# A change to a kernel

A Trainium2 kernel in raw Bass. Each change is traced through the code before it is run; then its result is given, and at the end why.

## The inputs

From the reference program:

~~~python
kernel_name = 'mk_gnn_preln_d1_gnn_r64_739004'
_drawn_inputs = setup_inputs
def setup_inputs(seed: int=0):
    np.random.seed(seed)
    _w = jnp.asarray
    def _rec_inputs():
        import jax
        import jax.numpy as jnp
        _gk = jax.random.key(seed)
        x = -0.000202 + 1 * jax.random.normal(jax.random.fold_in(_gk, 1), (100000, 128), jnp.float32)
        _s = jax.random.randint(jax.random.fold_in(_gk, 2), (25000,), 0, 100000, jnp.int32)
        _d = jax.random.randint(jax.random.fold_in(_gk, 3), (25000,), 0, 100000, jnp.int32)
        _loop = jnp.arange(100000, dtype=jnp.int32)
        src = jnp.concatenate([_s, _d, _loop])
        dst = jnp.concatenate([_d, _s, _loop])
        _o = jnp.argsort(dst, stable=True)
        src = src[_o]
        dst = dst[_o]
        return (x, src, dst)
    x, src, dst = _rec_inputs()
    def _L0_gnn_setup():
        import jax, jax.numpy as jnp
        import numpy as np
        N_NODES = 50000
        N_EDGES = 12500
        D_IN, D_HID, D_OUT = (128, 256, 128)
        key = jax.random.key(seed)
        ks = jax.random.split(key, 12)
        s = lambda k, fi, fo: jax.random.normal(k, (fi, fo), jnp.float32) * (1.0 / np.sqrt(fi))
        return {'features': jax.random.normal(ks[0], (N_NODES, D_IN), jnp.float32), 'ws0': s(ks[1], D_IN, D_HID), 'wn0': s(ks[2], D_IN, D_HID), 'b0': jnp.zeros((D_HID,), jnp.float32), 'ws1': s(ks[3], D_HID, D_HID), 'wn1': s(ks[4], D_HID, D_HID), 'b1': jnp.zeros((D_HID,), jnp.float32), 'ws2': s(ks[5], D_HID, D_OUT), 'wn2': s(ks[6], D_HID, D_OUT), 'b2': jnp.zeros((D_OUT,), jnp.float32), 'src': jax.random.randint(ks[7], (N_EDGES,), 0, N_NODES, jnp.int32), 'dst': jax.random.randint(ks[8], (N_EDGES,), 0, N_NODES, jnp.int32)}
    _L0_gnn_all = _L0_gnn_setup()
    _L0_gnn_in = {k: v for k, v in _L0_gnn_all.items() if k in ('ws0', 'wn0', 'b0', 'ws1', 'wn1', 'b1', 'ws2', 'wn2', 'b2')}
    del _L0_gnn_all
    return {'x': x, 'src': src, 'dst': dst, 'L0_gnn_ws0': _L0_gnn_in['ws0'], 'L0_gnn_wn0': _L0_gnn_in['wn0'], 'L0_gnn_b0': _L0_gnn_in['b0'], 'L0_gnn_ws1': _L0_gnn_in['ws1'], 'L0_gnn_wn1': _L0_gnn_in['wn1'], 'L0_gnn_b1': _L0_gnn_in['b1'], 'L0_gnn_ws2': _L0_gnn_in['ws2'], 'L0_gnn_wn2': _L0_gnn_in['wn2'], 'L0_gnn_b2': _L0_gnn_in['b2']}
def setup_inputs(seed=0):
    import zlib
    import numpy as np
    out = dict(_drawn_inputs(seed))
    spreads = {'L0_gnn_b0': (0.0, 0.1), 'L0_gnn_b1': (0.0, 0.1), 'L0_gnn_b2': (0.0, 0.1)}
    factors = {}
    for name, (base, spread) in spreads.items():
        noise = np.random.default_rng([zlib.crc32(name.encode()), seed]).standard_normal(out[name].shape)
        drawn = base * np.exp(spread * noise) if base else spread * noise
        out[name] = jnp.asarray(drawn.astype(out[name].dtype))
    for name, factor in factors.items():
        out[name] = (out[name] * factor).astype(out[name].dtype)
    return out
~~~

## The kernel

This version passes the check below. Parts that the changes do not touch are left out, as marked.

~~~python
import concourse.bass as bass
from concourse import mybir
from contextlib import ExitStack
FP32 = mybir.dt.float32
FP32R = mybir.dt.float32r
I32 = mybir.dt.int32
ALU = mybir.AluOpType
ACT = mybir.ActivationFunctionType
AX = mybir.AxisListType
P = 128
N_NODES = 100000
N_EDGES = 150000
D = 128
H = 256
PAIR = 2 * P
SLOTS = 4
PAIRS = -(-N_NODES // (PAIR * SLOTS)) * SLOTS
TILES = 2 * PAIRS
N_PAD = TILES * P
GROUP = 4 * P
GROUPS = N_PAD // GROUP
CHUNKS = 7
TP = TILES // CHUNKS
ROW = 120
ROWS = N_EDGES // ROW
WROWS = 3
WIN = WROWS * ROW
EP = 125
EW = N_EDGES // EP
SENTINEL = 1 << 20
EPS = 1e-5
NORM_SLOTS = 7
NORM_BEFORE_KEYS = 3
NORM_AFTER_KEYS = NORM_BEFORE_KEYS + P // 8
L1_SPLIT = 1
LAYER_MEM = 5 * CHUNKS * WIN
class Step:
    def __init__(self, use, slot, total, looped, slots):
        self.use, self.slot, self.total, self.looped, self.slots = use, slot, total, looped, slots
        self.n = use * slots + slot if not looped or slot else use * slots
        self.half = slot % 2
    def back(self, lag):
        at = self.slot - lag
        rounds = at // self.slots
        return Step(self.use + rounds if rounds else self.use, at % self.slots, self.total, self.looped, self.slots)
    def live(self):
        return self.looped or 0 <= self.n < self.total
    def has(self, earlier):
        return self.looped or self.n >= earlier
def peeled(step, first, last, total, slots=SLOTS):
    for n in range(first, last):
        step(Step(n // slots, n % slots, total, False, slots))
def looped(eng, step, first_use, last_use, total, slots=SLOTS):
    with eng.Fori(first_use, last_use) as i:
        for slot in range(slots):
            step(Step(i, slot, total, True, slots))
def pipeline(eng, step, total, lag, rounds=2, slots=SLOTS):
    assert lag < rounds * slots and total % slots == 0
    peeled(step, 0, rounds * slots, total, slots)
    looped(eng, step, rounds, total // slots, total, slots)
    peeled(step, total, total + lag, total, slots)
def build(nc, x, src, dst, ws0, wn0, b0, ws1, wn1, b1, ws2, wn2, b2, out):
    h0_dram = nc.dram_tensor("h0_rows", [N_PAD, D], FP32).ap()
    p_dram = nc.dram_tensor("p_rows", [N_PAD, H], FP32).ap()
    q_dram = nc.dram_tensor("q_rows", [N_PAD, H], FP32).ap()
    z_dram = nc.dram_tensor("z_rows", [N_PAD, D], FP32).ap()
    h0_sums = nc.dram_tensor("h0_sums", [N_PAD, D], FP32).ap()
    p_sums = nc.dram_tensor("p_sums", [N_PAD, H], FP32).ap()
    z_sums = nc.dram_tensor("z_sums", [N_PAD, D], FP32).ap()
    y_dram = nc.dram_tensor("y_rows", [N_PAD, D], FP32).ap()
    samples_dram = nc.dram_tensor("dst_samples", [EP, EW // ROW], FP32).ap()
    degree_dram = nc.dram_tensor("general_degrees", [N_PAD, 1], FP32).ap()
# ... lines 73 to 76 left out
    with ExitStack() as ctx:
        def sb(name, shape, dt=FP32):
            return ctx.enter_context(nc.sbuf_tensor(name, shape, dt))
        def sem(name):
            return ctx.enter_context(nc.semaphore(name))
        def sems(name, n=SLOTS):
            return [sem(f"{name}{i}") for i in range(n)]
# ... lines 84 to 93 left out
        b0_col = sb("b0_col", [P, 2])
        b1_rows = sb("b1_rows", [P, H])
        b2_rows = sb("b2_rows", [P, D])
        slot_index = sb("slot_index", [P, TILES], I32)
# ... lines 98 to 104 left out
        taken = [0]
        def part(a, b):
            at = taken[0]
            taken[0] += a * b
            assert taken[0] <= LAYER_MEM
            return layer_mem[:, at:at + a * b].rearrange("p (a b) -> p a b", a=a)
# ... lines 111 to 130 left out
        nodes_in = sb("nodes_in", [TP, CHUNKS])
        top8 = sb("top8", [TP, CHUNKS, 8])
        keys = sb("keys", [TP, CHUNKS, P])
        keys_t = sb("keys_t", [P, TILES])
        empty_t = sb("empty_t", [P, TILES])
        key_i = sb("key_i", [P, TILES], I32)
        node_i = sb("node_i", [P, TILES], I32)
        faults = sb("faults", [P, 8])
        fault_sum = sb("fault_sum", [P, 1])
        loaded_rows = [sb(f"loaded_rows{i}", [P, 2 * H]) for i in range(SLOTS)]
        stored_rows = [sb(f"stored_rows{i}", [P, 2 * H]) for i in range(SLOTS)]
        norm_rows = [t[:, :].rearrange("p (j f) -> p j f", j=4) for t in (loaded_rows + stored_rows)[:NORM_SLOTS]]
        stats = [sb(f"stats{i}", [P, 4, 6]) for i in range(NORM_SLOTS)]
        moments = [sb(f"moments{i}", [P, 4, 2]) for i in range(NORM_SLOTS)]
        std = [sb(f"std{i}", [P, 4]) for i in range(NORM_SLOTS)]
        rstd = [sb(f"rstd{i}", [P, 4]) for i in range(NORM_SLOTS)]
        shift = [sb(f"shift{i}", [P, 4]) for i in range(NORM_SLOTS)]
        own = [t[:, :].rearrange("p (j f) -> p j f", j=2) for t in loaded_rows]
        nbr = [part(2, H) for i in range(SLOTS)]
        nbr_hi = [sb(f"nbr_hi{i}", [P, 2, H], FP32R) for i in range(2)]
        nbr_lo = [sb(f"nbr_lo{i}", [P, 2, H], FP32R) for i in range(2)]
        gather_at = [sb(f"gather_at{i}", [P, 2], I32) for i in range(SLOTS)]
        select = [sb(f"select{i}", [P, 2, P], FP32R) for i in range(2)]
        degree = [sb(f"degree{i}", [P, 2]) for i in range(2)]
        own_scaled = [part(2, D) for i in range(2)]
        agg = [part(2, H) for i in range(2)]
        cat_hi = [sb(f"cat_hi{i}", [P, 2, PAIR], FP32R) for i in range(2)]
        cat_lo = [sb(f"cat_lo{i}", [P, 2, PAIR], FP32R) for i in range(2)]
        h1 = [part(2, PAIR) for i in range(2)]
        hid_hi = [sb(f"hid_hi{i}", [P, 2, PAIR], FP32R) for i in range(2)]
        hid_lo = [sb(f"hid_lo{i}", [P, 2, PAIR], FP32R) for i in range(2)]
        p_out = [t[:, :].rearrange("p (j f) -> p j f", j=2) for t in stored_rows]
        q_out = [part(2, H) for i in range(SLOTS)]
        q_rest = [part(2, H) for i in range(2)]
        z_out = [part(2, D) for i in range(SLOTS)]
        y_out = [part(2, D) for i in range(SLOTS)]
        x_in = [part(2, D) for i in range(SLOTS)]
        distance = [part(2, P) for i in range(2)]
        y_plus_sums = [part(2, D) for i in range(2)]
        x_plus_b2 = [part(2, D) for i in range(2)]
        src_all = win_src_mem[0:EP, 0:EW]
        ge_base = keys_t
        ge_taken = [0]
        def ge_part(rows, width):
            at = ge_taken[0]
            ge_taken[0] += width
            assert ge_taken[0] <= CHUNKS * WIN
            return wf_key_mem[0:rows, at:at + width]
        zero_rows = ge_part(P, 4 * H)
        ge_dst_b = ge_part(EP, EP)
        ge_same = ge_part(EP, EP)
        ge_before = ge_part(EP, EP)
        ge_mask = ge_part(EP, EP)
        ge_msg = ge_part(EP, H)
        ge_cur = ge_part(EP, H)
        ge_new = ge_part(EP, H)
        ge_src = sb("ge_src", [EP, 1], I32)
        ge_at = sb("ge_at", [EP, 1], I32)
        ge_put_at = sb("ge_put_at", [EP, 1], I32)
        ge_dst = sb("ge_dst", [EP, 1])
        ge_dup = sb("ge_dup", [EP, 1])
        ge_count = sb("ge_count", [EP, 1])
        ge_deg = sb("ge_deg", [EP, 1])
        ge_deg_new = sb("ge_deg_new", [EP, 1])
        ps = {k: [ctx.enter_context(nc.psum_tensor(f"ps_{k}{i}", [P, 512], FP32)) for i in range(2)]
              for k in ("agg", "turn", "hid", "out")}
        w_loaded, bias_loaded = sem("w_loaded"), sem("bias_loaded")
# ... lines 198 to 206 left out
        nbr_cleared = sem("nbr_cleared")
        x_loaded, stats_done, moments_ready = sems("x_loaded", NORM_SLOTS), sem("stats_done"), sem("moments_ready")
        std_ready, recip_done, norm_ready = sem("std_ready"), sem("recip_done"), sem("norm_ready")
        h0_ready, h0_stored = sem("h0_ready"), sems("h0_stored", NORM_SLOTS)
        class Layer:
            def __init__(self, n):
                self.own_loaded = sems(f"own_loaded_{n}_")
                self.index_copied = sem(f"index_copied_{n}")
                self.gathered = sems(f"gathered_{n}_")
                self.selected = sem(f"selected_{n}")
                if n == 1:
                    self.distance_made = sem("distance_made")
                self.summed = sem(f"summed_{n}")
                self.rows_ready = sem(f"rows_ready_{n}")
                self.stored = sems(f"stored_{n}_")
                if n < 2:
                    self.nbr_hi_ready = sem(f"nbr_hi_ready_{n}")
                    self.nbr_split = sem(f"nbr_split_{n}")
                    self.agg_ready = sem(f"agg_ready_{n}")
                    self.turned = sem(f"turned_{n}")
                    self.hi_ready = sem(f"turned_hi_ready_{n}")
                    self.lo_ready = sem(f"turned_lo_ready_{n}")
                    self.dense_done = sem(f"dense_done_{n}")
                if n == 0:
                    self.own_scaled = sem("own_scaled_done")
                    self.degree_done = sem("degree_done")
                    self.recip_done = sem("inv_degree_done")
                    self.scale_ready = sem("scale_ready")
                    self.hid_done = sem("hid_done")
                    self.h1_made = sem("h1_made")
                    self.h1_hi_ready = sem("h1_hi_ready")
                    self.h1_lo_ready = sem("h1_lo_ready")
                    self.p_ready = sem("p_ready")
                    self.q_rest_ready = sem("q_rest_ready")
                if n == 1:
                    self.z_ready = sem("z_ready")
                if n == 2:
                    self.x_loaded = sems("x_in_loaded")
                    self.y_added = sem("y_added")
        sp_may_load = sem("sp_may_load")
        pool_may_go = sem("pool_may_go")
        L0, L1, L2 = Layer(0), Layer(1), Layer(2)
        ge_loaded, ge_zeroed = sem("ge_loaded"), sem("ge_zeroed")
        ge_dve, ge_spread, ge_turned, ge_index = sem("ge_dve"), sem("ge_spread"), sem("ge_turned"), sem("ge_index")
        ge_fetched, ge_summed, ge_new_ready, ge_put = (
            sems("ge_fetched", 3), sem("ge_summed"), sem("ge_new_ready"), sems("ge_put", 3))
        ge_zero_made, ge_base_loaded, ge_index_set = sem("ge_zero_made"), sem("ge_base_loaded"), sem("ge_index_set")
        ge_cleared = sem("ge_cleared")
        ge_nodes_set = sem("ge_nodes_set")
        def pair_rows(table, s):
            return table[bass.ds(s.n * PAIR, PAIR), :].rearrange("(j p) f -> p j f", p=P)
        def group_rows(table, s):
            return table[bass.ds(s.n * GROUP, GROUP), :].rearrange("(p j) f -> p j f", p=P)
        def sum_bank(layer, s):
            return (ps["agg"] + ps["hid"])[s.half if layer is L0 else s.slot][:, :]
        def out_bank(j):
            return ps["out"][j][:, :]
        def all_stored(eng, stored, per_slot):
            for one in stored:
                eng.wait_ge(one, per_slot * 16)
        SLOT_USES = PAIRS // SLOTS
        GENERAL = [(h0_dram, h0_sums, D), (p_dram, p_sums, H), (z_dram, z_sums, D)]
        ZERO_ROWS = 4 * P
        block = ctx.enter_context(nc.Block())
        @block.sync
        def _(sp):
            sp.dma_start(dst_all[:, :], dst_flat).then_inc(dst_loaded, 16)
# ... lines 274 to 281 left out
            sp.dma_start(weights[:, W2:W2 + 2, D:2 * D], ws2.rearrange("(k p) n -> p k n", p=P)).then_inc(w_loaded, 16)
            for rows, b in ((b1_rows, b1), (b2_rows, b2)):
                sp.dma_start(rows[:, :], b.rearrange("(a n) -> a n", a=1).to_broadcast([P, b.shape[0]])
                             ).then_inc(bias_loaded, 16)
# ... lines 286 to 290 left out
            def load_x(s):
                if not s.live():
                    return
                if s.has(NORM_SLOTS):
                    sp.wait_ge(h0_stored[s.slot], s.use * 16)
                    sp.sem_inc(sp_may_load, 1)
                sp.dma_start(norm_rows[s.slot][:, :, :], group_rows(x, s)).then_inc(x_loaded[s.slot], 16)
            pipeline(sp, load_x, GROUPS, 0, slots=NORM_SLOTS)
            def general(pass_no):
                table, sums, width = GENERAL[pass_no]
                with sp.If(sp.value_load(general_flag[0:1, 0:1], min_val=0, max_val=1) != 0):
# ... lines 302 to 308 left out
                    with sp.Fori(0, GROUPS) as i:
                        sp.dma_start(sums[bass.ds(i * ZERO_ROWS, ZERO_ROWS), :]
                                     .rearrange("(p j) f -> p (j f)", p=P),
                                     zero_rows[:, 0:4 * width]).then_inc(ge_zeroed, 16)
# ... lines 313 to 320 left out
            def load_own(layer, table, width, s, freed):
                if not s.live():
                    return
                if s.has(SLOTS):
                    sp.wait_ge(freed, s.back(SLOTS).n + 1)
                    sp.sem_inc(sp_may_load, 1)
                sp.dma_start(own[s.slot][:, :, 0:width], pair_rows(table, s)).then_inc(layer.own_loaded[s.slot], 16)
# ... lines 328 to 330 left out
            pipeline(sp, lambda s: load_own(L0, h0_dram, D, s, L0.turned), PAIRS, 0)
            all_stored(sp, L0.stored, 2 * SLOT_USES)
            general(1)
            def layer1_transfers(s):
                load_own(L1, q_dram, H, s, L1.agg_ready)
                t = s.back(8)
                if t.live():
                    sp.wait_ge(L1.rows_ready, t.n + 1)
                    sp.sem_inc(sp_may_load, 1)
                    sp.dma_start(pair_rows(z_dram, t), z_out[t.slot][:, :, :]).then_inc(L1.stored[t.slot], 16)
                    sp.dma_start(pair_rows(y_dram, t), y_out[t.slot][:, :, :]).then_inc(L1.stored[t.slot], 16)
            pipeline(sp, layer1_transfers, PAIRS, 8, rounds=3)
            all_stored(sp, L1.stored, 2 * SLOT_USES)
            general(2)
            def layer2_loads(s):
                if s.live() and s.has(SLOTS):
                    sp.wait_ge(L2.rows_ready, s.back(SLOTS).n + 1)
                    sp.sem_inc(sp_may_load, 1)
                sp.dma_start(own[s.slot][:, :, 0:D], pair_rows(y_dram, s)).then_inc(L2.own_loaded[s.slot], 16)
                sp.dma_start(x_in[s.slot][:, :, :], pair_rows(x, s)).then_inc(L2.x_loaded[s.slot], 16)
            pipeline(sp, layer2_loads, PAIRS, 0)
            all_stored(sp, L2.stored, SLOT_USES)
        @block.gpsimd
        def _(pool):
# ... lines 355 to 362 left out
            for c in range(CHUNKS):
                for r in range(WROWS):
                    for rows, win in ((dst_rows, win_dst), (src_rows, win_src)):
                        pool.indirect_dma_start(win[:, c, r * ROW:(r + 1) * ROW], None, rows,
                                                bass.IndirectOffsetOnAxis(row_index[:, r, c:c + 1], axis=0),
                                                bounds_check=ROWS - 1, oob_is_err=False).then_inc(win_gathered, 16)
            limit = pool.alloc_register("last_row")
# ... lines 370 to 408 left out
            def gathers(layer, table, width):
                def gather(s):
                    if not s.live():
                        return
                    if s.has(SLOTS):
                        pool.wait_ge(L0.nbr_split if layer is L0 else layer.summed, s.back(SLOTS).n + 1)
                    pool.wait_ge(layer.index_copied, s.n + 1)
                    pool.sem_inc(pool_may_go, 1)
                    for j in range(2):
                        pool.indirect_dma_start(nbr[s.slot][:, j, 0:width], None, table,
                                                bass.IndirectOffsetOnAxis(gather_at[s.slot][:, j:j + 1], axis=0),
                                                bounds_check=last_row, oob_is_err=False
                                                ).then_inc(layer.gathered[s.slot], 16)
                def step(s):
# ... lines 423 to 426 left out
                    if t.live():
                        pool.wait_ge(L0.h1_hi_ready, t.n + 1)
                        if t.has(2):
                            pool.wait_ge(L0.dense_done, t.back(2).n + 1)
                        pool.sem_inc(pool_may_go, 1)
                        pool.tensor_tensor(hid_lo[t.half][:, :, :], h1[t.half][:, :, :],
# ... lines 433 to 438 left out
            def gather_pass(layer, pass_no):
                table, sums, width = GENERAL[pass_no]
                with pool.If(pool.value_load(general_flag[0:1, 0:1], min_val=0, max_val=1) != 0):
                    gathers(layer, sums, width)
                with pool.Else():
                    gathers(layer, table, width)
# ... lines 445 to 461 left out
        def _(act):
# ... lines 463 to 482 left out
            def nbr_hi_part(layer, s, tiles, width):
                if not s.live():
                    return
                act.wait_ge(layer.gathered[s.slot], (s.use + 1) * 32)
                if s.has(2):
                    act.wait_ge(layer.summed, s.back(2).n + 1)
                act.activation(nbr_hi[s.half][:, 0:tiles, 0:width], nbr[s.slot][:, 0:tiles, 0:width], ACT.Copy
                               ).then_inc(layer.nbr_hi_ready, 1)
            def layer0(first):
                nbr_hi_part(L0, first, 2, H)
                s = first.back(2)
                if s.live():
                    act.wait_ge(L0.own_loaded[s.slot], (s.use + 1) * 16)
                    act.wait_ge(L0.scale_ready, s.n + 1)
                    if s.has(2):
# ... lines 498 to 503 left out
                if t.live():
                    act.wait_ge(L0.dense_done, t.n + 1)
                    if t.has(SLOTS):
                        act.wait_ge(L0.stored[t.slot], t.use * 32)
                    for j in range(2):
                        last = act.activation(p_out[t.slot][:, j, :], out_bank(j)[:, 0:H], ACT.Copy)
                    last.then_inc(L0.p_ready, 1)
                t = first.back(3)
                if t.live():
# ... lines 513 to 518 left out
                if u.live():
                    act.wait_ge(L0.rows_ready, u.n + 1)
                    act.dma_start(pair_rows(p_dram, u), p_out[u.slot][:, :, :]).then_inc(L0.stored[u.slot], 16)
                    act.dma_start(pair_rows(q_dram, u), q_out[u.slot][:, :, :]).then_inc(L0.stored[u.slot], 16)
                t = first.back(4)
                if t.live():
# ... lines 525 to 533 left out
            def layer1(first):
# ... lines 535 to 549 left out
                if t.live():
                    act.wait_ge(L1.dense_done, t.n + 1)
                    if t.has(SLOTS):
                        act.wait_ge(L1.stored[t.slot], t.use * 32)
                    act.activation(z_out[t.slot][:, :, :],
                                   ps["out"][t.half][:, :].rearrange("p (j f) -> p j f", j=2)[:, :, 0:D],
                                   ACT.Copy).then_inc(L1.z_ready, 1)
                t = first.back(3)
                if t.live():
                    act.wait_ge(L1.turned, t.n + 1)
                    if t.has(2):
                        act.wait_ge(L1.dense_done, t.back(2).n + 1)
                    act.activation(hid_hi[t.half][:, :, :], ps["turn"][t.half][:, :].rearrange("p (k n) -> p k n", k=2),
                                   ACT.Relu).then_inc(L1.hi_ready, 1)
            pipeline(act, layer1, PAIRS, 5, rounds=3)
            def layer2(s):
                u = s.back(1)
                if u.live():
                    act.wait_ge(L2.rows_ready, u.n + 1)
                    act.dma_start(pair_rows(out, u), y_out[u.slot][:, :, :]).then_inc(L2.stored[u.slot], 16)
            pipeline(act, layer2, PAIRS, 1)
        @block.vector
        def _(dve):
# ... lines 573 to 584 left out
            def own_step(ins):
                done[0] += 1
                ins.then_inc(prep, 1)
                dve.wait_ge(prep, done[0])
# ... lines 589 to 606 left out
            def norm_step(s):
                if s.live():
                    dve.wait_ge(x_loaded[s.slot], (s.use + 1) * 16)
                    for j in range(4):
                        last = dve.bn_stats(stats[s.slot][:, j, :], norm_rows[s.slot][:, j, :])
# ... lines 612 to 624 left out
                if t.live():
                    dve.wait_ge(recip_done, t.n + 1)
                    dve.scalar_tensor_tensor(shift[t.slot][:, :], moments[t.slot][:, :, 0], -1.0, rstd[t.slot][:, :],
                                             op0=ALU.mult, op1=ALU.mult).then_inc(norm_ready, 1)
            peeled(norm_step, 0, 2 * NORM_SLOTS, GROUPS, NORM_SLOTS)
            looped(dve, norm_step, 2, NORM_BEFORE_KEYS, GROUPS, NORM_SLOTS)
# ... lines 631 to 649 left out
            own_step(dve.scalar_tensor_tensor(wf_key[:, :, :], wf_key[:, :, :], 1.0, wf_in[:, :, :],
                                              op0=ALU.add, op1=ALU.mult))
            own_step(dve.tensor_scalar(nodes_in[:, :], tile_base[:, :], -1.0, float(N_NODES), op0=ALU.mult, op1=ALU.add))
            own_step(dve.tensor_scalar(nodes_in[:, :], nodes_in[:, :], 0.0, float(P), op0=ALU.max, op1=ALU.min))
            own_step(dve.tensor_tensor(nodes_in[:, :], nodes_in[:, :], loop_count[:, :], ALU.not_equal))
# ... lines 655 to 658 left out
            with dve.Fori(NORM_BEFORE_KEYS, NORM_AFTER_KEYS) as i:
# ... lines 660 to 663 left out
                dve.wait_ge(prep, r * 2 + (picked + 1))
                dve.tensor_copy(keys[:, :, bass.ds(r * 8, 8)], top8[:, :, :])
                for c in range(CHUNKS):
                    last = dve.match_replace(wf_key[:, c, :], top8[:, c, :], wf_key[:, c, :], 0.0)
# ... lines 668 to 676 left out
            own_step(dve.tensor_copy(keys_t[:, 4 * TP:TILES], ps["turn"][1][:, 0:(CHUNKS - 4) * TP]))
            dve.tensor_scalar(key_i[:, :], keys_t[:, :], -1.0, None, op0=ALU.add)
            own_step(dve.tensor_scalar(empty_t[:, :], keys_t[:, :], 0.0, -float(SENTINEL), op0=ALU.is_equal,
                                       op1=ALU.mult))
            dve.tensor_scalar(slot_index[:, :], key_i[:, :], 7, None, op0=ALU.logical_shift_right)
            own_step(dve.tensor_scalar(node_i[:, :], key_i[:, :], P - 1, None, op0=ALU.bitwise_and))
            own_step(dve.tensor_tensor(slot_node[:, :], node_i[:, :], empty_t[:, :], ALU.add))
            dve.wait_ge(faults_summed, 1)
            own_step(dve.reduce_sum(fault_sum[:, :], ps["out"][0][:, 0:8], AX.X))
# ... lines 686 to 691 left out
            def general(pass_no):
                table, sums, width = GENERAL[pass_no]
                with dve.If(dve.value_load(general_flag[0:1, 0:1], min_val=0, max_val=1) != 0):
# ... lines 695 to 702 left out
                    with dve.Fori(0, EW) as i:
                        def mine(ins):
                            own[0] += 1
                            ins.then_inc(ge_dve, 1)
                            dve.wait_ge(ge_dve, i * steps + (first * steps + own[0]))
                        column = dst_all[:, bass.ds(i, 1)]
                        dve.tensor_copy(ge_src[:, :], src_all[:, bass.ds(i, 1)])
                        dve.tensor_copy(ge_at[:, :], column)
                        mine(dve.tensor_copy(ge_dst[:, :], column))
                        dve.tensor_scalar(ge_dst_b[:, :], iota_row[0:EP, 0:EP], 0.0, ge_dst[:, :], op0=ALU.mult,
                                          op1=ALU.add).then_inc(ge_spread, 1)
                        dve.wait_ge(ge_turned, i + (first + 1))
                        mine(dve.tensor_scalar(ge_same[:, :], ps["hid"][1][0:EP, 0:EP], ge_dst[:, :], None,
                                               op0=ALU.is_equal))
                        dve.reduce_sum(ge_count[:, :], ge_same[:, :], AX.X)
                        mine(dve.tensor_tensor(ge_mask[:, :], ge_same[:, :], ge_before[:, :], ALU.mult))
                        mine(dve.reduce_sum(ge_dup[:, :], ge_mask[:, :], AX.X))
                        mine(dve.tensor_scalar(ge_dup[:, :], ge_dup[:, :], 0.0, float(SENTINEL), op0=ALU.is_gt,
                                               op1=ALU.mult))
                        mine(dve.tensor_tensor(ge_put_at[:, :], ge_dst[:, :], ge_dup[:, :], ALU.add))
                        dve.sem_inc(ge_index, 1)
                        dve.wait_ge(ge_summed, i + (first + 1))
                        fetches = 3 if with_degree else 2
                        dve.wait_ge(ge_fetched[pass_no], i * (16 * fetches) + 16 * fetches)
                        if with_degree:
                            dve.tensor_tensor(ge_deg_new[:, :], ge_deg[:, :], ge_count[:, :], ALU.add)
                        dve.tensor_tensor(ge_new[:, 0:width], ps["hid"][0][0:EP, 0:width], ge_cur[:, 0:width],
                                          ALU.add).then_inc(ge_new_ready, 1)
                        puts = 2 if with_degree else 1
                        dve.wait_ge(ge_put[pass_no], i * (16 * puts) + 16 * puts)
                    if with_degree:
                        dve.wait_ge(ge_base_loaded, 16)
                        dve.wait_ge(ge_index_set, 1)
                        dve.tensor_scalar(base_degree[:, :], ge_base[:, :], 1.0, None, op0=ALU.max)
                        dve.tensor_scalar(slot_node[:, :], ge_base[:, :], 0.0, iota_col[:, :], op0=ALU.mult,
                                          op1=ALU.add).then_inc(ge_nodes_set, 1)
                        dve.wait_ge(ge_nodes_set, 1)
            def copies_index(layer, s):
                if not s.live():
                    return
                if s.has(SLOTS):
                    dve.wait_ge(layer.gathered[s.slot], s.use * 32)
                dve.tensor_copy(gather_at[s.slot][:, :], slot_index[:, bass.ds(s.n * 2, 2)]
                                ).then_inc(layer.index_copied, 1)
            def selects(layer, s):
                if not s.live():
                    return
                if s.has(2):
                    dve.wait_ge(layer.summed, s.back(2).n + 1)
                for j in range(2):
                    last = dve.tensor_scalar(select[s.half][:, j, :], iota_row[:, :],
                                             slot_node[:, bass.ds(s.n * 2 + j, 1)], None, op0=ALU.is_equal)
                last.then_inc(layer.selected, 1)
            def nbr_lo_part(layer, s, tiles, width):
                if not s.live():
                    return
                dve.wait_ge(layer.nbr_hi_ready, s.n + 1)
                if s.has(2):
                    dve.wait_ge(layer.summed, s.back(2).n + 1)
                dve.tensor_tensor(nbr_lo[s.half][:, 0:tiles, 0:width], nbr[s.slot][:, 0:tiles, 0:width],
                                  nbr_hi[s.half][:, 0:tiles, 0:width].bitcast(FP32), ALU.subtract
                                  ).then_inc(layer.nbr_split, 1)
            def means(layer, s, width, added):
                dve.wait_ge(layer.summed, s.n + 1)
                if s.has(2):
                    dve.wait_ge(layer.turned, s.back(2).n + 1)
                for j in range(2):
                    last = dve.scalar_tensor_tensor(agg[s.half][:, j, 0:width],
                                                    sum_bank(layer, s)[:, j * H:j * H + width],
                                                    inv_degree[:, bass.ds(s.n * 2 + j, 1)],
                                                    added[:, j, 0:width], op0=ALU.mult, op1=ALU.add)
                last.then_inc(layer.agg_ready, 1)
            general(0)
            def layer0(first):
                copies_index(L0, first)
                t = first.back(11)
                if t.live():
                    dve.wait_ge(L0.p_ready, t.n + 1)
                    if t.has(SLOTS):
                        dve.wait_ge(L0.stored[t.slot], t.use * 32)
                    if t.has(2):
                        dve.wait_ge(L0.rows_ready, t.back(2).n + 1)
                    for j in range(2):
                        last = dve.scalar_tensor_tensor(q_rest[t.half][:, j, :], p_out[t.slot][:, j, :],
                                                        self_scale[:, bass.ds(t.n * 2 + j, 1)], b1_rows[:, :],
                                                        op0=ALU.mult, op1=ALU.add)
                    last.then_inc(L0.q_rest_ready, 1)
                t = first.back(8)
                if t.live():
                    dve.wait_ge(L0.hi_ready, t.n + 1)
                    if t.has(2):
                        dve.wait_ge(L0.hid_done, t.back(2).n + 1)
                    dve.tensor_tensor(cat_lo[t.half][:, :, :], ps["turn"][t.half][:, :].rearrange("p (k n) -> p k n", k=2),
                                      cat_hi[t.half][:, :, :].bitcast(FP32), ALU.subtract).then_inc(L0.lo_ready, 1)
                selects(L0, first.back(4))
                t = first.back(11)
                if t.live():
                    dve.wait_ge(L0.q_rest_ready, t.n + 1)
                    for j in range(2):
                        last = dve.tensor_tensor(q_out[t.slot][:, j, :], out_bank(j)[:, H:2 * H],
                                                 q_rest[t.half][:, j, :], ALU.add)
                    last.then_inc(L0.rows_ready, 1)
                nbr_lo_part(L0, first.back(4), 2, H)
                s = first.back(5)
                if s.live():
                    dve.wait_ge(L0.summed, s.n + 1)
                    two = bass.ds(s.n * 2, 2)
                    counts = sum_bank(L0, s).rearrange("p (j f) -> p j f", j=2)[:, :, D]
                    dve.scalar_tensor_tensor(degree[s.half][:, :], counts, fast[:, :], base_degree[:, two],
                                             op0=ALU.mult, op1=ALU.add).then_inc(L0.degree_done, 1)
                t = s.back(4)
                if t.live():
                    dve.wait_ge(L0.h1_made, t.n + 1)
                    if t.has(2):
                        dve.wait_ge(L0.dense_done, t.back(2).n + 1)
                    dve.tensor_copy(hid_hi[t.half][:, :, :], h1[t.half][:, :, :]).then_inc(L0.h1_hi_ready, 1)
                if s.live():
                    dve.wait_ge(L0.degree_done, s.n + 1)
                    dve.reciprocal(inv_degree[:, two], degree[s.half][:, :]).then_inc(L0.recip_done, 1)
                if s.live():
                    dve.wait_ge(L0.recip_done, s.n + 1)
                    dve.tensor_scalar(self_scale[:, two], inv_degree[:, two], fast[:, :], None, op0=ALU.mult
                                      ).then_inc(L0.scale_ready, 1)
                t = s.back(1)
                if t.live():
                    dve.wait_ge(L0.own_scaled, t.n + 1)
                    means(L0, t, D, own_scaled[t.half])
            dve.wait_ge(nbr_cleared, 2 * SLOTS)
            dve.wait_ge(bias_loaded, 32)
            pipeline(dve, layer0, PAIRS, 11, rounds=4)
            general(1)
            def layer1(first):
                copies_index(L1, first)
                nbr_lo_part(L1, first.back(4), L1_SPLIT, H)
                s = first.back(5)
                t = s.back(2)
                if t.live():
                    dve.wait_ge(L1.hi_ready, t.n + 1)
                    if t.has(2):
                        dve.wait_ge(L1.dense_done, t.back(2).n + 1)
                    dve.scalar_tensor_tensor(hid_lo[t.half][:, :, :],
                                             ps["turn"][t.half][:, :].rearrange("p (k n) -> p k n", k=2), 0.0,
# ... lines 845 to 847 left out
                if t.live():
                    dve.wait_ge(L1.z_ready, t.n + 1)
                    if t.has(SLOTS):
                        dve.wait_ge(L1.stored[t.slot], t.use * 32)
                    for j in range(2):
                        last = dve.scalar_tensor_tensor(y_out[t.slot][:, j, :], z_out[t.slot][:, j, :],
                                                        self_scale[:, bass.ds(t.n * 2 + j, 1)],
                                                        ps["out"][t.half][:, j * H + D:(j + 1) * H],
                                                        op0=ALU.mult, op1=ALU.add)
                    last.then_inc(L1.rows_ready, 1)
                if s.live():
                    dve.wait_ge(L1.own_loaded[s.slot], (s.use + 1) * 16)
                    means(L1, s, H, own[s.slot])
            pipeline(dve, layer1, PAIRS, 9, rounds=4)
            general(2)
            def layer2(first):
# ... lines 864 to 866 left out
                if s.live():
                    dve.wait_ge(L2.own_loaded[s.slot], (s.use + 1) * 16)
                    dve.wait_ge(L2.summed, s.n + 1)
                    if s.has(2):
                        dve.wait_ge(L2.rows_ready, s.back(2).n + 1)
                    for j in range(2):
                        last = dve.scalar_tensor_tensor(y_plus_sums[s.half][:, j, :],
                                                        sum_bank(L2, s)[:, j * H:j * H + D],
                                                        inv_degree[:, bass.ds(s.n * 2 + j, 1)],
                                                        own[s.slot][:, j, 0:D], op0=ALU.mult, op1=ALU.add)
                    dve.wait_ge(L2.x_loaded[s.slot], (s.use + 1) * 16)
                    dve.tensor_tensor(x_plus_b2[s.half][:, :, :], x_in[s.slot][:, :, :],
                                      b2_rows[:, :].rearrange("p (a f) -> p a f", a=1).to_broadcast([P, 2, D]),
                                      ALU.add).then_inc(L2.y_added, 1)
                t = s.back(1)
                if t.live():
                    dve.wait_ge(L2.y_added, t.n + 1)
                    if t.has(SLOTS):
                        dve.wait_ge(L2.stored[t.slot], t.use * 16)
                    dve.tensor_tensor(y_out[t.slot][:, :, :], y_plus_sums[t.half][:, :, :], x_plus_b2[t.half][:, :, :],
                                      ALU.add).then_inc(L2.rows_ready, 1)
            pipeline(dve, layer2, PAIRS, 6, rounds=3)
        @block.tensor
        def _(pe):
# ... lines 891 to 915 left out
            def sums(layer, s, width, split):
# ... lines 917 to 920 left out
                if split < 2:
                    pe.wait_ge(layer.gathered[s.slot], (s.use + 1) * 32)
                pe.wait_ge(layer.selected, s.n + 1)
                banks = 2 if layer is L0 else SLOTS
                if s.has(banks):
                    pe.wait_ge(layer.y_added if layer is L2 else layer.agg_ready, s.back(banks).n + 1)
                for j in range(2):
                    o = sum_bank(layer, s)[:, j * H:j * H + width]
                    if j < split:
                        nc.tensor.matmul(o, select[s.half][:, j, :], nbr_hi[s.half][:, j, 0:width],
                                         start=True, stop=False)
                        last = nc.tensor.matmul(o, select[s.half][:, j, :], nbr_lo[s.half][:, j, 0:width],
                                                start=False, stop=True)
                    else:
                        last = nc.tensor.matmul(o, select[s.half][:, j, :].bitcast(FP32), nbr[s.slot][:, j, 0:width],
                                                start=True, stop=True)
                last.then_inc(layer.summed, 1)
            pe.wait_ge(w_ready, 1)
            pe.wait_ge(flag_set, 1)
            pe.wait_ge(nbr_cleared, 2 * SLOTS)
            general(0)
            def product(o, pairs):
                terms = [t for (a_hi, a_lo), (b_hi, b_lo) in pairs
                         for t in ((a_hi, b_hi), (a_hi, b_lo), (a_lo, b_hi))]
                for n, (a, b) in enumerate(terms):
                    ins = nc.tensor.matmul(o, a, b, start=n == 0, stop=n == len(terms) - 1)
                return ins
            def layer0(s):
                sums(L0, s, H, 2)
                t = s.back(5)
                if t.live():
                    pe.wait_ge(L0.h1_lo_ready, t.n + 1)
                    if t.has(1):
                        pe.wait_ge(L0.p_ready, t.back(1).n + 1)
                        pe.wait_ge(L0.rows_ready, t.back(1).n + 1)
                    for j in range(2):
                        nodes = slice(j * P, (j + 1) * P)
                        last = product(out_bank(j), [
                            ((hid_hi[t.half][:, m, nodes], hid_lo[t.half][:, m, nodes]),
                             tuple(w[:, W1 + 2 * m:W1 + 2 * m + 2, :].rearrange("p t n -> p (t n)") for w in (w_hi, w_lo)))
                            for m in range(2)])
                    last.then_inc(L0.dense_done, 1)
                t = s.back(2)
                if t.live():
                    pe.wait_ge(L0.agg_ready, t.n + 1)
                    pe.wait_ge(L0.own_loaded[t.slot], (t.use + 1) * 16)
                    if t.has(2):
                        pe.wait_ge(L0.lo_ready, t.back(2).n + 1)
                    for j in range(2):
                        for k, rows in enumerate((own[t.slot], agg[t.half])):
                            at = k * PAIR + j * P
                            last = nc.tensor.matmul(ps["turn"][t.half][:, at:at + P], rows[:, j, 0:D], ident[:, :],
                                                    is_transpose=True, start=True, stop=True)
                    last.then_inc(L0.turned, 1)
                t = s.back(3)
                if t.live():
                    pe.wait_ge(L0.lo_ready, t.n + 1)
                    if t.has(2):
                        pe.wait_ge(L0.h1_made, t.back(2).n + 1)
                    for m in range(2):
                        out_features = slice(m * P, (m + 1) * P)
                        last = product(ps["hid"][t.half][:, m * PAIR:(m + 1) * PAIR],
                                       [((w_hi[:, W0 + k, out_features], w_lo[:, W0 + k, out_features]),
                                         (cat_hi[t.half][:, k, :], cat_lo[t.half][:, k, :])) for k in range(2)])
                    last.then_inc(L0.hid_done, 1)
            pipeline(pe, layer0, PAIRS, 5)
            general(1)
            def layer1(s):
                sums(L1, s, H, L1_SPLIT)
                t = s.back(3)
                if t.live():
                    pe.wait_ge(L1.lo_ready, t.n + 1)
                    if t.has(2):
                        pe.wait_ge(L1.z_ready, t.back(2).n + 1)
                        pe.wait_ge(L1.rows_ready, t.back(2).n + 1)
                    for j in range(2):
                        o = ps["out"][t.half][:, j * H:(j + 1) * H]
                        nodes = slice(j * P, (j + 1) * P)
                        last = product(o, [((hid_hi[t.half][:, m, nodes], hid_lo[t.half][:, m, nodes]),
                                            (w_hi[:, W2 + m, :], w_lo[:, W2 + m, :])) for m in range(2)])
                    last.then_inc(L1.dense_done, 1)
                t = s.back(1)
                if t.live():
# ... lines 1004 to 1015 left out
INPUTS = ["x", "src", "dst", "L0_gnn_ws0", "L0_gnn_wn0", "L0_gnn_b0", "L0_gnn_ws1", "L0_gnn_wn1", "L0_gnn_b1",
          "L0_gnn_ws2", "L0_gnn_wn2", "L0_gnn_b2"]
def kernel(**inputs):
# ... lines 1019 to 1023 left out
    for name in INPUTS:
# ... lines 1025 to 1030 left out
        args.append(nc.dram_tensor(f"in_{name}", a.shape, mybir.dt.from_np(a.dtype), kind="ExternalInput").ap())
    out = nc.dram_tensor("out_rows", (N_PAD, D), FP32, kind="ExternalOutput").ap()
# ... lines 1033 to 1036 left out
~~~

## The check

Each version is built for the chip and then run in the instruction-level simulator with its race detector on. The run must end, and the outputs must be finite and agree with the reference within bounds. A version can fail by a data race, a semaphore race, a deadlock, NaN or inf, wrong values, a read of memory that it has not written, or a refusal by the build. The simulator fills memory that was never written with NaN and refuses most reads of bytes that still belong to an earlier tile.

## Change 1, to the kernel above

~~~diff
--- before.py
+++ after.py
@@ -161,7 +161,7 @@
         hid_lo = [sb(f"hid_lo{i}", [P, 2, PAIR], FP32R) for i in range(2)]
         p_out = [t[:, :].rearrange("p (j f) -> p j f", j=2) for t in stored_rows]
         q_out = [part(2, H) for i in range(SLOTS)]
-        q_rest = [part(2, H) for i in range(2)]
+        q_part = [part(2, H) for i in range(2)]
         z_out = [part(2, D) for i in range(SLOTS)]
         y_out = [part(2, D) for i in range(SLOTS)]
         x_in = [part(2, D) for i in range(SLOTS)]
@@ -237,7 +237,7 @@
                     self.h1_hi_ready = sem("h1_hi_ready")
                     self.h1_lo_ready = sem("h1_lo_ready")
                     self.p_ready = sem("p_ready")
-                    self.q_rest_ready = sem("q_rest_ready")
+                    self.q_part_ready = sem("q_part_ready")
                 if n == 1:
                     self.z_ready = sem("z_ready")
                 if n == 2:
@@ -778,15 +778,12 @@
                 t = first.back(11)
                 if t.live():
                     dve.wait_ge(L0.p_ready, t.n + 1)
-                    if t.has(SLOTS):
-                        dve.wait_ge(L0.stored[t.slot], t.use * 32)
                     if t.has(2):
                         dve.wait_ge(L0.rows_ready, t.back(2).n + 1)
                     for j in range(2):
-                        last = dve.scalar_tensor_tensor(q_rest[t.half][:, j, :], p_out[t.slot][:, j, :],
-                                                        self_scale[:, bass.ds(t.n * 2 + j, 1)], b1_rows[:, :],
-                                                        op0=ALU.mult, op1=ALU.add)
-                    last.then_inc(L0.q_rest_ready, 1)
+                        last = dve.tensor_tensor(q_part[t.half][:, j, :], out_bank(j)[:, H:2 * H], b1_rows[:, :],
+                                                 ALU.add)
+                    last.then_inc(L0.q_part_ready, 1)
                 t = first.back(8)
                 if t.live():
                     dve.wait_ge(L0.hi_ready, t.n + 1)
@@ -797,10 +794,13 @@
                 selects(L0, first.back(4))
                 t = first.back(11)
                 if t.live():
-                    dve.wait_ge(L0.q_rest_ready, t.n + 1)
+                    dve.wait_ge(L0.q_part_ready, t.n + 1)
+                    if t.has(SLOTS):
+                        dve.wait_ge(L0.stored[t.slot], t.use * 32)
                     for j in range(2):
-                        last = dve.tensor_tensor(q_out[t.slot][:, j, :], out_bank(j)[:, H:2 * H],
-                                                 q_rest[t.half][:, j, :], ALU.add)
+                        last = dve.scalar_tensor_tensor(q_out[t.slot][:, j, :], p_out[t.slot][:, j, :],
+                                                        self_scale[:, bass.ds(t.n * 2 + j, 1)], q_part[t.half][:, j, :],
+                                                        op0=ALU.mult, op1=ALU.add)
                     last.then_inc(L0.rows_ready, 1)
                 nbr_lo_part(L0, first.back(4), 2, H)
                 s = first.back(5)
@@ -952,7 +952,7 @@
                     pe.wait_ge(L0.h1_lo_ready, t.n + 1)
                     if t.has(1):
                         pe.wait_ge(L0.p_ready, t.back(1).n + 1)
-                        pe.wait_ge(L0.rows_ready, t.back(1).n + 1)
+                        pe.wait_ge(L0.q_part_ready, t.back(1).n + 1)
                     for j in range(2):
                         nodes = slice(j * P, (j + 1) * P)
                         last = product(out_bank(j), [
~~~

### Trace

1. The diff, hunk by hunk.
- Hunk 1: `q_rest` becomes `q_part`, still `part(2, H)` twice, at the same place in `layer_mem`.
- Hunk 2: the semaphore `q_rest_ready` becomes `q_part_ready`.
- Hunk 3 (DVE `layer0`, first block at `t = first.back(11)`): the wait on `L0.stored[t.slot]` leaves. The op becomes `q_part = out_bank(j)[:, H:2*H] + b1_rows`, so the PSUM read of `ps["out"][0..1]` moves here and the read of `p_out` leaves.
- Hunk 4 (second block at `back(11)`): it waits on `q_part_ready`, then on `L0.stored[t.slot]`, and writes `q_out = p_out * self_scale + q_part`.
- Hunk 5 (PE `layer0`): before overwriting both out banks, PE waits on `q_part_ready` of pair t-1 instead of `rows_ready`.

2. Names and space. `q_part` is `[128, 2, 256]` fp32 twice, as `q_rest` was, so `taken[0]` is unchanged and the semaphore count too. In the printed code the old names stand only on the lines the diff rewrites. Parts of `layer0` on ACT and Pool are left out and are not judged.

3. Values. Before: `q_out = psum + (p * scale + b1)`. After: `q_out = p * scale + (psum + b1)`. The three terms are the same, with fp32 rounding in another order. `product(out_bank(j), ...)` writes 512 columns, two weight rows of H each, so columns 256 to 511 of bank j are written before `dense_done` rises. Index j selects the same bank, `p_out` row and `self_scale` column `t.n * 2 + j` as before.

4. Operands. The new `tensor_tensor` has one PSUM input and one SBUF input; the Trainium skill's page "PSUM — Partial Sum Buffer" allows a VectorE instruction at most one tensor input from PSUM, which is met. The new `scalar_tensor_tensor` has `p_out`, `q_part` and the pointer `self_scale`, all indexed `[:, ...]` from the first partition, shapes 128 by 256 and 128 by 1. `b1_rows` is loaded behind `dve.wait_ge(bias_loaded, 32)`, ahead of the pipeline.

5. Does the earlier PSUM read collide with ACT or precede the data? ACT waits `dense_done >= n+1`, copies `out_bank(j)[:, 0:H]` for j = 0, 1, and the last copy raises `p_ready`. The same page says ScalarE and VectorE reading one bank together collide even on disjoint columns, and that the ScalarE and VectorE queues are strict FIFO. DVE keeps `dve.wait_ge(L0.p_ready, t.n + 1)` ahead of its read: for n = 0 the value 1, for n = 391 the value 392 (PAIRS = ceil(100000/1024) * 4 = 98 * 4 = 392). That wait orders the read after PE's write and after ACT's copies. ACT's copy for n+1 needs `dense_done >= n+2`, which step 6 puts behind this read.

6. Can PE overwrite a bank that is still read? For pair n PE waits `p_ready >= n` and `q_part_ready >= n` (`t.back(1).n + 1`). Pair 0 has no wait. Pair 1 waits for 1, raised by the j = 1 add of pair 0. Pair 200 waits for 200, pair 391 for 391. After the change the only layer 0 readers of the out banks are ACT's copies and the `q_part` adds; the second block reads SBUF only. The increment is attached to the last add with `last.then_inc`, the form the old PSUM read used with `rows_ready`. Both readers are named in PE's waits.

7. `q_part` reuse, two halves. Pair n writes half n % 2, last read by the second block of pair n-2. `dve.wait_ge(L0.rows_ready, t.back(2).n + 1)` stays in the first block: pair 2 waits for 1, pair 391 for 390. The read follows `dve.wait_ge(L0.q_part_ready, t.n + 1)`, so the same-engine read after write has its semaphore.

8. The moved `stored` wait. It protects `q_out[t.slot]` against the store of pair n-4. The first block writes only `q_part`, which no DMA touches, so it loses nothing. The wait now stands directly before the `q_out` write: pair 4 (use 1, slot 0) waits for 32, pair 391 (use 97, slot 3) for 3104. Can the count overshoot through pair n's own stores? They need `rows_ready >= n+1`, raised only after this wait, so 32 * use means both stores of n-4 have landed.

9. The later read of `p_out[t.slot]`. Writer: ACT, behind `p_ready >= n+1`, waited on earlier in the same DVE step. Overwrite: ACT's copy for n+4 waits `L0.stored[slot] >= (use+1) * 32`. Those stores are issued after `act.wait_ge(L0.rows_ready, u.n + 1)`, and `rows_ready` is raised by the very op that reads `p_out`. For n = 0: read, `rows_ready` = 1, two stores, `stored[0]` = 32, copy of pair 4. The chain is whole.

10. The later read of `self_scale`. Column 2n+j is written once at lag 5, behind `scale_ready`. The chain runs `scale_ready` (ACT waits) to `own_scaled`, `agg_ready`, `turned`, on to `dense_done` and `p_ready`; part of it is on left-out ACT lines. The read is now later on the same queue and still behind the `p_ready` wait, so no order is lost.

11. What else did PE's wait on `rows_ready` carry? It told PE that `q_out` and `p_out` work of pair n-1 was done; PE touches neither. The old first block's `stored` wait also reached PE through it; PE writes nothing the stores read. At the layer boundary, L1's first dense products (t = 0, 1) write `ps["out"]` with no direct wait on the last L0 readers. They wait `L1.lo_ready >= 1`, a DVE result later in DVE's program than `dve.wait_ge(L0.q_part_ready, 392)`, which itself follows `p_ready >= 392`. The line that increments `L1.lo_ready` is left out. On the printed waits both last readers are complete by then.

12. Deadlock. PE's new wait is met earlier than the old one, since `q_part_ready` reaches n+1 before `rows_ready` does. DVE's `stored` wait moved later within the same step, past the `cat_lo` op and `selects`, so those are held less. The stores it needs depend on `rows_ready` of n-4, raised four DVE steps before. No wait asks for more than it did.

13. Semaphore counts. `q_part_ready` has one producer, one increment per live pair, 392 in all; the lag 11 with `rounds=4` (16 peeled steps) is unchanged. PE at n and DVE at n+1 each wait for a value that one increment reaches. `rows_ready` keeps its single producer and its ACT and DVE waiters.

14. Weighing. No step led to a fault. The riskiest new access is DVE's read of `out_bank(j)[:, H:2 * H]` in the first block, closed ahead by `dve.wait_ge(L0.p_ready, t.n + 1)` and behind by `pe.wait_ge(L0.q_part_ready, t.back(1).n + 1)`. Next is the late `p_out` read, closed by `act.wait_ge(L0.rows_ready, u.n + 1)` and ACT's `stored` wait. The remaining doubt lies in left-out lines. The version is expected to pass.

Verdict before the run: it passes the check (chance of passing: 90 in 100).

### Result

The version passed the check.

## Why change 1 passed

A near version failed with a data race:

~~~text
PsumBankConflict: PSUM bank conflict (core 0): Activation READ(ps_out0) and the earlier DVE READ(ps_out0) both use PSUM bank 6, partitions 0-31, and nothing orders them: the earlier instruction is DVE instruction #2322 and engine Activation is only synchronized with DVE instructions through #2309.
Prior Instruction I-3731 : DVE TensorTensor wait:S[dense_done_0]>=1 out=[dt.float32@layer_mem_set+6656:[[12600, 128], [1, 256]]] in=[dt.float32@ps_out0_set+256:[[512, 128], [1, 256]], dt.float32@b1_rows_set:[[256, 128], [1, 256]]] op=AluOpType.add 
[cut]
~~~

From that version to this one:

~~~diff
--- before.py
+++ after.py
@@ -778,5 +778,5 @@
                 t = first.back(11)
                 if t.live():
-                    dve.wait_ge(L0.dense_done, t.n + 1)
+                    dve.wait_ge(L0.p_ready, t.n + 1)
                     if t.has(2):
                         dve.wait_ge(L0.rows_ready, t.back(2).n + 1)
@@ -796,5 +796,4 @@
                 if t.live():
                     dve.wait_ge(L0.q_part_ready, t.n + 1)
-                    dve.wait_ge(L0.p_ready, t.n + 1)
                     if t.has(SLOTS):
                         dve.wait_ge(L0.stored[t.slot], t.use * 32)
~~~

The change moves DVE's read of `out_bank(j)[:, H:2 * H]` into the first block at `back(11)`, while ScalarE copies `out_bank(j)[:, 0:H]` from the same banks. The Trainium skill's page "PSUM — Partial Sum Buffer" states the deciding rule: two engines on one bank and quadrant collide, reads against reads and disjoint columns included. The message applies the same rule.

The line that keeps it right is `dve.wait_ge(L0.p_ready, t.n + 1)` ahead of the `q_part` add. `p_ready` rises on ScalarE's last copy, so DVE reads after both copies. The original kernel had this wait in the same block, ahead of its later PSUM read.

The near version had `dve.wait_ge(L0.dense_done, t.n + 1)` there and waited on `p_ready` only in the second block, after the PSUM read. Both engines were then released by `dense_done` alone. The message names that add: I-3731, `wait:S[dense_done_0]>=1`, reading `ps_out0_set+256` with `b1_rows_set`, so pair 0, j = 0. The Activation read of `ps_out0` is likely the `p_out` copy; its text is cut.

ScalarE's copy for the next pair is also ordered: it needs `dense_done`, which PE raises only after `pe.wait_ge(L0.q_part_ready, t.back(1).n + 1)`. The chip itself was not run.

The trace in hindsight. Step 5 decided it: it asked whether the earlier PSUM read collides with ScalarE's copies and closed it with the `p_ready` wait, the line whose replacement produced the near version's conflict. Step 6 closed the overwrite side. Steps 2, 10 and 11 rested partly on left-out lines: other uses of the old names, the ScalarE links from `scale_ready` to `dense_done`, and the increment of `L1.lo_ready`. The pass settles these for the simulator's check: no stale name remained, and no race was reported on `self_scale` or on `ps["out"]` at the layer boundary.

To carry over. When a VectorE read of a PSUM bank moves earlier and ScalarE reads other columns of that bank, check that the two reads are ordered, as here by the wait on ScalarE's completion semaphore, and not both released by the matmul's alone. Check also that TensorE's wait before overwriting the bank covers the op that now reads it.
